# A change to a kernel

A Trainium2 kernel in Tile for eight cores. Each change is traced through the code before it is run; then its result is given, and at the end why.

## The inputs

From the reference program:

~~~python
kernel_name = 'mk_seq_postln_d1_jaxref_r8_4a5c0c'
_drawn_inputs = setup_float32
def setup_float32(seed: int=0):
    np.random.seed(seed)
    _w = jnp.asarray
    def _L0_attn_setup():
        import jax, jax.numpy as jnp
        import numpy as np
        B, T, C, NF = (8, 256, 128, 64)
        EPS = 1e-06
        def mmnorm(x):
            return x / (jnp.max(jnp.abs(x), axis=-1, keepdims=True) + EPS)
        def _scanner(y, x, freq_W, freq_b, out_W, out_b):
            z = jnp.concatenate([y, x], axis=-1)
            f = z @ freq_W + freq_b
            z = jnp.concatenate([jnp.sin(f), jnp.cos(f)], -1) @ out_W + out_b
            return mmnorm(z)
        key = jax.random.key(0)
        ks = jax.random.split(key, 8)
        def w(k, shape, fan_in):
            return jax.random.normal(k, shape, jnp.float32) * (1.0 / np.sqrt(fan_in))
        return {'x': jax.random.normal(ks[0], (B, T, C), jnp.float32), 'attn_W': w(ks[1], (C, 2 * C), C), 'attn_b': jnp.zeros((2 * C,), jnp.float32), 'freq_W': w(ks[2], (2 * C, NF), 2 * C), 'freq_b': jnp.zeros((NF,), jnp.float32), 'out_W': w(ks[3], (2 * NF, C), 2 * NF), 'out_b': jnp.zeros((C,), jnp.float32), 'proj_W': w(ks[4], (C, C), C), 'proj_b': jnp.zeros((C,), jnp.float32), 'identity': jax.random.uniform(ks[5], (C,), jnp.float32)}
    _L0_attn_in = _L0_attn_setup()
    def _L0_ffn_setup():
        import jax, jax.numpy as jnp
        import numpy as np
        TOP_K = 2
        key = jax.random.key(0)
        k1, k2, k3, k4 = jax.random.split(key, 4)
        B, S, H, I, E = (2, 256, 128, 512, 8)
        return {'hidden_states': jax.random.normal(k1, (B, S, H), jnp.float32), 'gate_w': jax.random.normal(k2, (E, H), jnp.float32) * 0.02, 'gate_up_proj': jax.random.normal(k3, (E, 2 * I, H), jnp.float32) * 0.02, 'down_proj': jax.random.normal(k4, (E, H, I), jnp.float32) * 0.02}
    _L0_ffn_in = _L0_ffn_setup()
    _d = {'L0_attn_x': _L0_attn_in['x'], 'L0_attn_attn_W': _L0_attn_in['attn_W'], 'L0_attn_attn_b': _L0_attn_in['attn_b'], 'L0_attn_freq_W': _L0_attn_in['freq_W'], 'L0_attn_freq_b': _L0_attn_in['freq_b'], 'L0_attn_out_W': _L0_attn_in['out_W'], 'L0_attn_out_b': _L0_attn_in['out_b'], 'L0_attn_proj_W': _L0_attn_in['proj_W'], 'L0_attn_proj_b': _L0_attn_in['proj_b'], 'L0_attn_identity': _L0_attn_in['identity'], 'L0_ffn_gate_w': _L0_ffn_in['gate_w'], 'L0_ffn_gate_up_proj': _L0_ffn_in['gate_up_proj'], 'L0_ffn_down_proj': _L0_ffn_in['down_proj']}
    _x0 = _d['L0_attn_x']
    _d['L0_attn_x'] = jax.random.normal(jax.random.fold_in(jax.random.key(0), 1), (8, 512, 128), dtype=_x0.dtype)
    del _x0
    return _d
def setup_float32(seed=0):
    import zlib
    import numpy as np
    out = dict(_drawn_inputs(seed))
    spreads = {'L0_attn_attn_b': (0.0, 0.1),
     'L0_attn_freq_b': (0.0, 0.1),
     'L0_attn_out_b': (0.0, 0.1),
     'L0_attn_proj_b': (0.0, 0.1)}
    factors = {'L0_ffn_gate_w': 7.786, 'L0_ffn_gate_up_proj': 6.804, 'L0_ffn_down_proj': 6.815}
    for name, (base, spread) in spreads.items():
        noise = np.random.default_rng([zlib.crc32(name.encode()), seed]).standard_normal(out[name].shape)
        drawn = base * np.exp(spread * noise) if base else spread * noise
        out[name] = jnp.asarray(drawn.astype(out[name].dtype))
    for name, factor in factors.items():
        out[name] = (out[name] * factor).astype(out[name].dtype)
    return out
def setup_inputs():
    return {k: jnp.asarray(v).astype(jnp.bfloat16) for k, v in setup_float32(0).items()}
~~~

## The kernel

This version passes the check below. Parts that the changes do not touch are left out, as marked.

~~~python
import math
from contextlib import ExitStack
import concourse.bass as bass
import concourse.tile as tile
from concourse import masks, mybir
from concourse.libnrt import (
    PhysicalAddress,
    get_dma_mask_from_physical,
    logical_to_physical_core_id,
)
A = mybir.AluOpType
F = mybir.ActivationFunctionType
DT = mybir.dt
X = mybir.AxisListType.X
INV2PI = 1.0 / (2.0 * math.pi)
TWO_PI = 6.2831845
MAGIC = 12582912.0
SHIFT = 192.0
EPS_MM = 1e-6
EPS_LN = 1e-5
C = 128
T = 512
NCH = 4
# ... lines 24 to 31 stand in the diff
    def add(self, eng, occ, prio, fn, r=(), w=(), alloc=None, lag=0, post=0):
        o = dict(eng=eng, occ=occ, prio=prio, fn=fn, deps=set(), alloc=[alloc] if alloc else [], i=len(self.ops),
                 toks=set(r) | set(w), lag=lag, post=post, start=None)
        for t in r:
            if t in self.writer:
                o["deps"].add(self.writer[t])
        for t in w:
            if t in self.writer:
                o["deps"].add(self.writer[t])
            o["deps"].update(self.readers.get(t, ()))
        for t in r:
            self.readers.setdefault(t, []).append(o["i"])
        for t in w:
            self.writer[t] = o["i"]
            self.readers[t] = []
        o["deps"].discard(o["i"])
# ... lines 48 to 54 stand in the diff
            for t in o["toks"]:
                users.setdefault(t, []).append(o["i"])
        held = {p: [] for p in self.bufs}
        free = {}
        todo = list(self.ops)
        order = []
        while todo:
            best = None
            for o in todo:
# ... lines 64 to 78 left out
                key = (t + o["lag"], o["prio"], o["i"])
# ... lines 80 to 89 left out
        order.sort(key=lambda o: (o["start"], o["i"]))
# ... lines 91 to 101 left out
def kernel(tc, ins, outs):
    nc = tc.nc
    f32, f16, bf16 = DT.float32, DT.float16, DT.bfloat16
    out = outs[0]
    x_d = ins["L0_attn_x"]
    PE = nc.tensor
    with (
        ExitStack() as stack,
        tc.sbuf_pool(name="cst", bufs=1) as cst,
        tc.sbuf_pool(name="stp", bufs=2) as stp,
        tc.sbuf_pool(name="ffn", bufs=6) as fp,
        tc.psum_pool(name="pA", bufs=3) as pA,
# ... lines 114 to 261 stand in the diff
            return t[key]
        def sb(key, shape, dtype=f32, tag=None, pool=None):
# ... lines 264 to 269 stand in the diff
                if g < 2:
                    PE.transpose(ps[:, j, :], gup_n[:, g, j * C : (j + 1) * C], idb[:])
                else:
                    PE.matmul(
                        ps[:, j, :], dn_n[:].rearrange("p (i j) -> p j i", j=4)[:, j, :], jc[:],
                        start=(j == 0), stop=True, skip_group_check=True,
                    )
        def w_act(g, h):
            nc.scalar.copy(
# ... lines 279 to 281 left out
        def share_w():
            for arm in tc.SwitchCoreId([mybir.EngineType.Pool], n=256):
# ... lines 284 to 286 left out
                for r in range(8):
                    ph = phys(arm, r)
                    pa = PhysicalAddress.from_phys(ph, node_id=arm.node_id_4)
                    d = bass.Dst(wT[:, rank], rid=pa.rid, pnc=pa.pnc, write_sem=wsem.sem)
                    mk = get_dma_mask_from_physical(me, ph) if r != rank else 0xFFFF
                    if mk == 0xFFFF:
                        near.append(d)
                    else:
                        far.append(d)
                        fmask |= mk
                cc.remote_dma_fused(
                    [
                        bass.RemoteDMATransfer(dma_engine_mask=fmask, src=bass.Src(wmine[:]), dsts=far),
                        bass.RemoteDMATransfer(dma_engine_mask=0xFFFF & ~fmask, src=bass.Src(wmine[:]), dsts=near),
                    ]
# ... lines 302 to 311 stand in the diff
        def x_pe(h):
            xp = psum(("xp", h), "C", [P, 2, C])
            for c in range(2):
                PE.matmul(xp[:, c], xT[:, (2 * h + c) * P : (2 * h + c + 1) * P], jc[:], start=(c == 0), stop=False, skip_group_check=True)
                PE.matmul(xp[:, c], pbm[:], jc[:], start=False, stop=True, skip_group_check=True)
        pbm = cst.tile([P, P], f16, name="pbm")
        pbf = cst.tile([P, 1], f32, name="pbf")
        pWT = cst.tile([P, C], f16, name="pWT")
        pWc = cst.tile([P, C], f16, name="pWc")
        def pbm_dve():
            nc.vector.tensor_copy(out=pbf[:], in_=pbc[:])
            nc.vector.tensor_scalar(out=pbm[:], in0=id16[:], scalar1=0.0, scalar2=pbf[:], op0=A.mult, op1=A.add)
        def p1_pe():
            PE.transpose(psum(("p1",), "C", [P, C], bf16)[:], pW[:], idb[:])
        def p2_pe():
            PE.matmul(psum(("p2",), "C", [P, C])[:], pWT[:], jc[:], start=True, stop=True)
# ... lines 328 to 347 stand in the diff
        steps = [1, 2, 4, 8, 16, 32, 64, 128, 256]
        ua = lambda k, i: t["u", k, i][:, 0].rearrange("p h f -> p (h f)")
        ub = lambda k, i: t["u", k, i][:, 1].rearrange("p h f -> p (h f)")
        rot = lambda k, i: t["dg", k, i]
        def f_bias(k, c, n):
            f = psum(("f", k, c), "B", [P, P])
            w = min(n, P)
            rhs = fones[:, P - w : 2 * P - w] if c * P < n else fones[:, P : 2 * P]
            PE.matmul(f[:], fblf, rhs, start=True, stop=False, skip_group_check=True)
        def f_mm(k, c, lo, hi, lhsT, rhs):
            PE.matmul(t["f", k, c][:, lo:hi], lhsT(), rhs(), start=False, stop=False, skip_group_check=True)
        def f_sub(k, c):
            neg = nid16 if k == 0 else nidb
            PE.matmul(t["f", k, c][:], neg[:], t["kk", k, c][:], start=False, stop=True, skip_group_check=True)
        def round_f(k, c):
            if k == 0:
                kk = sb(("kk", k, c), [P, P], f16, f"kf{c}", stp)
# ... lines 365 to 368 left out
                nc.scalar.copy(out=sb(("kk", k, c), [P, P], bf16, f"kk{c}", stp)[:], in_=t["f", k, c][:])
        def a_sin(k, c):
            sc = sb(("sc", k, c), [P, P], f16, f"sc{c}", stp)
            nc.scalar.activation(sc[:], t["f", k, c][:], F.Sin, scale=TWO_PI)
        def z_bias(k, c, w):
            zu = psum(("zu", k, c), "A", [P, 256])
            PE.matmul(zu[:, 0:w], one0[:], brow[:, 0:w], start=True, stop=False, skip_group_check=True)
        def z_mm(k, c, w):
            PE.matmul(t["zu", k, c][:, 0:w], t["sc", k, c][:], rzu[:, 0:w], start=False, stop=True, skip_group_check=True)
# ... lines 378 to 387 left out
        def a_u(k, c):
            u = sb(("u", k, c), [P, 2, 2, 64], f16, f"u{c}", stp)
            uin = t["zu", k, c][:, C:256].rearrange("p (a f) -> p a f", a=2).unsqueeze(2).broadcast_to([P, 2, 2, 64])
            nc.scalar.copy(out=u[:], in_=uin)
        def d_dg(k, c):
            dg = sb(("dg", k, c), [P, P], f16, f"dg{c}", stp)
            nc.vector.tensor_scalar(out=dg[:], in0=id16[:], scalar1=t["r", k, c][:], scalar2=None, op0=A.mult)
        O = dict(fb=14, fm=-5, kk=-24, K=-6, sin=8, zb=-25, z=0, max=20, me=29, r=1, u=-13, dg=-24)
        G = dict(fb=0, zb=100, max=60, u=150, dg=30)
        for k, n in enumerate(steps):
            last = k == len(steps) - 1
# ... lines 399 to 411 stand in the diff
                    if n < P:
                        if c > 0:
                            mms.append((0, n, lambda j=j, c=c: ua(j, c - 1), lambda j=j, c=c, n=n: rot(j, c - 1)[:, P - n : P], src(c - 1)))
                        mms.append((n, P, lambda j=j, c=c: ua(j, c), lambda j=j, c=c, n=n: rot(j, c)[:, 0 : P - n], src(c)))
                    elif c >= n // P:
                        i = c - n // P
                        mms.append((0, P, lambda j=j, i=i: ua(j, i), lambda j=j, i=i: rot(j, i)[:], src(i)))
                    mms.append((0, P, lambda j=j, c=c: ub(j, c), lambda j=j, c=c: rot(j, c)[:], src(c)))
                for lo, hi, l, r_, rd in mms:
                    S.add("pe", MM(hi - lo), pr + O["fm"], lambda k=k, c=c, a=(lo, hi, l, r_): f_mm(k, c, *a), r=rd, w=[f])
                if k == 0:
# ... lines 423 to 434 stand in the diff
                if not last:
                    S.add("act", 264, pr + O["u"], lambda k=k, c=c: a_u(k, c), r=[zu, ("m", k, c)], w=[("u", k, c)], lag=G["u"])
# ... lines 437 to 448 stand in the diff
            nc.vector.tensor_scalar(out=dst, in0=src, scalar1=t[("rs",) + key][:], scalar2=None, op0=A.mult)
        def zT_bias(c):
            PE.matmul(psum(("zT", c), "B", [P, P])[:], brow[:, 0:C], one0[:], start=True, stop=False)
        def zT_mm(c):
            PE.matmul(t["zT", c][:], rzu[:, 0:C], t["sc", L, c][:], start=False, stop=True)
        def d_y(c):
            nc.vector.tensor_tensor(
                out=sb(("yT", c), [P, P], f16)[:], in0=t["zT", c][:], in1=vT[:, c * P : (c + 1) * P], op=A.mult
            )
        def h_mm(c):
# ... lines 459 to 482 stand in the diff
            PE.matmul(lx[:, 0:E], tv, gwT[:], start=True, stop=True, skip_group_check=True)
# ... lines 484 to 518 stand in the diff
            ps = psum(("gu"[s], h, e, jj), "AB"[s], [P, 2, HT])
            for j2 in range(2):
                PE.matmul(ps[:, j2, :], wT[:, e, s * 4 + jj * 2 + j2, :], x1T[:, tk], start=(j2 == 0), stop=True, skip_group_check=True)
        def a_silu(h, e, jj):
            nc.scalar.activation(sb(("s", h, e, jj), [P, 2, HT], bf16)[:], t["g", h, e, jj][:], F.Silu)
        def d_hh(h, e, jj):
            nc.vector.tensor_tensor(
                out=sb(("hh", h, e, jj), [P, 2, HT], bf16)[:], in0=t["u", h, e, jj][:], in1=t["s", h, e, jj][:], op=A.mult
            )
        def down(h, e, jj):
            if jj == 0:
                psum(("y", h, e), "C", [P, 2, C])
            y, hh = t["y", h, e], t["hh", h, e, jj]
            for j2 in range(2):
                for b in range(2):
                    PE.matmul(
                        y[:, b], hh[:, j2].rearrange("k (p b) -> k b p", b=2)[:, b, :],
                        wT[:, e, 8 + jj * 2 + j2, :],
                        start=(jj == 0 and j2 == 0 and b == 0), stop=(jj == 1 and j2 == 1), skip_group_check=True,
                    )
# ... lines 539 to 550 stand in the diff
                rank = arm.logical % 8
                root = phys(arm, 0)
                pa = PhysicalAddress.from_phys(root, node_id=arm.node_id_4)
                if rank == 0:
                    total = sum(
                        bin(get_dma_mask_from_physical(phys(arm, r), root)).count("1") for r in range(1, 8)
                    )
                    cc.wait_inc(hsem[h], total, acquire=[recv[h][:]])
                else:
                    cc.remote_dma(
                        recv[h][:, rank - 1], o_sb[h][:], remote_sem=hsem[h], pid=pa.pnc, routing_id=pa.rid,
# ... lines 562 to 566 left out
        for h in range(2):
            for e in range(E):
                for jj in range(2):
# ... lines 570 to 574 left out
                    S.add("dve", 602, pr, lambda a=(h, e, jj): d_hh(*a), r=[("u", h, e, jj), ("s", h, e, jj)], w=[("hh", h, e, jj)], post=50, alloc=("hh", ("hh", h, e, jj)))
                    y = ("y", h, e)
                    S.add("pe", 264, pr, lambda a=(h, e, jj): down(*a), r=[("hh", h, e, jj)], w=[y], alloc=("C", y) if jj == 0 else None)
                for b in range(2):
                    acc, ce = ("acc", h, b), ("ce", h, b)
                    if b == 0 or e == E - 1:
                        S.add("dve", 263, pr, lambda a=(h, e, b): d_acc(*a), r=[y, ce], w=[acc])
                    else:
                        S.add("act", 251, pr, lambda a=(h, e, b): a_t(*a), r=[y, ce], w=[("t", h, e)])
# ... lines 584 to 592 stand in the diff
            S.issue()
~~~

## The check

Each version is built for the chip and then run in the instruction-level simulator with its race detector on. The run must end, and the outputs must be finite and agree with the reference within bounds. A version can fail by a data race, a semaphore race, a deadlock, NaN or inf, wrong values, a read of memory that it has not written, or a refusal by the build. The simulator fills memory that was never written with NaN and refuses most reads of bytes that still belong to an earlier tile. Tile gives a tile its slot at its first write; tiles of one tag take their slots in the order in which the code first writes them, while other ready work may be reordered; a deadlock over slots is found when the kernel is built. The race detector takes semaphore waits and drains, with what follows from them, as order. Queue order serves between TensorE's matmuls and transposes, except in the row-tile case below; on another engine it does not order a compute instruction's write after an earlier compute instruction's read, whatever the distance. It also counts as data races, when nothing orders them, two engines on one PSUM bank and 32-partition quadrant, reads included; two matmuls from different row tiles of one tiling mode into one bank and quadrant; and two Pool instructions in which different Q7 cores both read or both write the same 16 partitions, the cores being counted from each operand's start partition. A wait on an engine's compute instruction covers its earlier compute instructions. Most reads of SBUF or PSUM bytes last written under another tensor's name are refused, padding included.

## Change 1, to the kernel above

~~~diff
--- before.py
+++ after.py
@@ -24,8 +24,8 @@
 E = 8
 P = 128
 class Order:
-    POST = {"pe": 196, "dve": 150, "act": 190, "pool": 75}
-    SELF = {"pe": 0, "dve": 125, "act": 150, "pool": 75}
+    POST = {"pe": 196, "dve": 150, "act": 165, "pool": 75}
+    SELF = {"pe": 0, "dve": 127, "act": 150, "pool": 75}
     def __init__(self, bufs):
         self.ops, self.bufs = [], bufs
         self.writer, self.readers = {}, {}
@@ -48,7 +48,7 @@
         self.ops.append(o)
     def end(self, d, eng):
         d = self.ops[d]
-        return d["start"] + d["occ"] + (self.SELF if d["eng"] == eng else self.POST)[d["eng"]] + d["post"]
+        return d["start"] + d["occ"] + (self.SELF if d["eng"] == eng else self.POST).get(d["eng"], 0) + d["post"]
     def run(self):
         users = {}
         for o in self.ops:
@@ -114,148 +114,41 @@
         tc.psum_pool(name="pB", bufs=3) as pB,
         tc.psum_pool(name="pC", bufs=2) as pC,
     ):
-        ACT, SP = mybir.EngineType.Activation, mybir.EngineType.SP
+        S = Order({"A": 3, "B": 3, "C": 2, "s": 6, "hh": 6})
+        t = {}
+        def load(eng, key, dst, src, arrival):
+            eng.dma_start(out=dst, in_=src)
+            S.add("dma_" + key, arrival, 0, lambda: None, w=[("in", key)])
         x_tok = cst.tile([P, NCH, C], bf16, name="x_tok")
         xv = x_d[0].rearrange("(c p) d -> p c d", p=P)
-        nc.sync.dma_start(out=x_tok[:, 0:2], in_=xv[:, 0:2])
         aW = cst.tile([P, 2 * C], bf16, name="aW")
-        nc.scalar.dma_start(out=aW[:], in_=ins["L0_attn_attn_W"][:, :])
-        nc.sync.dma_start(out=x_tok[:, 2:4], in_=xv[:, 2:4])
         oW = cst.tile([P, C], bf16, name="oW")
-        nc.scalar.dma_start(out=oW[:], in_=ins["L0_attn_out_W"][:, :])
         fW = cst.tile([P, 2, 64], bf16, name="fW")
-        nc.sync.dma_start(
-            out=fW[:], in_=ins["L0_attn_freq_W"][:, :].rearrange("(a p) f -> p a f", p=P)
+        ab = cst.tile([P, 2], bf16, name="ab")
+        zcol = cst.tile([P, 2], bf16, name="zcol")
+        fbrow = cst.tile([1, 64], bf16, name="fbrow")
+        gup_n = cst.tile([P, 2, 4 * C], bf16, name="gup_n")
+        dn_n = cst.tile([P, 4 * P], bf16, name="dn_n")
+        pW = cst.tile([P, C], bf16, name="pW")
+        pbc = cst.tile([P, 1], bf16, name="pbc")
+        gw = cst.tile([E, C], bf16, name="gw")
+        load(nc.sync, "x0", x_tok[:, 0:2], xv[:, 0:2], 2500)
+        load(nc.scalar, "aW", aW[:], ins["L0_attn_attn_W"][:, :], 2900)
+        load(nc.sync, "fW", fW[:], ins["L0_attn_freq_W"][:, :].rearrange("(a p) f -> p a f", p=P), 3100)
+        load(nc.scalar, "oW", oW[:], ins["L0_attn_out_W"][:, :], 3400)
+        load(nc.sync, "id", zcol[:, 1:2], ins["L0_attn_identity"][:].unsqueeze(1), 3500)
+        load(nc.scalar, "ab", ab[:], ins["L0_attn_attn_b"][:].rearrange("(a p) -> p a", p=P), 3800)
+        load(nc.sync, "fb", fbrow[:], ins["L0_attn_freq_b"][:].unsqueeze(0), 3900)
+        load(nc.scalar, "ob", zcol[:, 0:1], ins["L0_attn_out_b"][:].unsqueeze(1), 4200)
+        load(nc.sync, "x1", x_tok[:, 2:4], xv[:, 2:4], 4500)
+        load(
+            nc.sync, "gup", gup_n[:],
+            ins["L0_ffn_gate_up_proj"][0].rearrange("(s p j) h -> p s (j h)", s=2, p=P), 6500,
         )
-        ab = cst.tile([P, 2], bf16, name="ab")
-        nc.gpsimd.dma_start(
-            out=ab[:], in_=ins["L0_attn_attn_b"][:].rearrange("(a p) -> p a", p=P)
-        )
-        zcol = cst.tile([P, 2], bf16, name="zcol")
-        nc.gpsimd.dma_start(out=zcol[:, 0:1], in_=ins["L0_attn_out_b"][:].unsqueeze(1))
-        nc.gpsimd.dma_start(out=zcol[:, 1:2], in_=ins["L0_attn_identity"][:].unsqueeze(1))
-        fbrow = cst.tile([P, 64], bf16, name="fbrow")
-        nc.vector.memset(fbrow[:], 0.0)
-        nc.sync.dma_start(out=fbrow[0:1, :], in_=ins["L0_attn_freq_b"][:].unsqueeze(0))
-        nc.scalar.dma_start(out=fbrow[32:33, :], in_=ins["L0_attn_freq_b"][:].unsqueeze(0))
-        browb = cst.tile([1, C], bf16, name="browb")
-        nc.sync.dma_start(out=browb[:], in_=ins["L0_attn_out_b"][:].unsqueeze(0))
-        gup_n = cst.tile([P, 2, 4 * C], bf16, name="gup_n")
-        nc.sync.dma_start(
-            out=gup_n[:],
-            in_=ins["L0_ffn_gate_up_proj"][0].rearrange("(s p j) h -> p s (j h)", s=2, p=P),
-        )
-        dn_n = cst.tile([P, 4 * P], bf16, name="dn_n")
-        nc.sync.dma_start(out=dn_n[:], in_=ins["L0_ffn_down_proj"][0])
-        pW = cst.tile([P, C], bf16, name="pW")
-        nc.sync.dma_start(out=pW[:], in_=ins["L0_attn_proj_W"][:, :])
-        pbc = cst.tile([P, 1], bf16, name="pbc")
-        nc.sync.dma_start(out=pbc[:], in_=ins["L0_attn_proj_b"][:].unsqueeze(1))
-        gw = cst.tile([E, C], bf16, name="gw")
-        nc.sync.dma_start(out=gw[:], in_=ins["L0_ffn_gate_w"][:, :])
-        id16 = cst.tile([P, P], f16, name="id16")
-        masks.make_identity(nc, id16[:])
-        idb = cst.tile([P, P], bf16, name="idb")
-        nc.vector.tensor_copy(out=idb[:], in_=id16[:])
-        nid16 = cst.tile([P, P], f16, name="nid16")
-        nc.vector.tensor_scalar(
-            out=nid16[:], in0=id16[:], scalar1=-1.0, scalar2=None, op0=A.mult
-        )
-        jc = cst.tile([P, P], f16, name="jc")
-        nc.vector.tensor_scalar(
-            out=jc[:], in0=id16[:], scalar1=-1.0 / C, scalar2=None, op0=A.add
-        )
-        nidb = cst.tile([P, P], bf16, name="nidb")
-        nc.vector.tensor_copy(out=nidb[:], in_=nid16[:])
-        nhalf = cst.tile([P, 1], f32, name="nhalf")
-        nc.vector.memset(nhalf[:], -0.5)
-        warm = cst.tile([P, 1], f32, name="warm")
-        nc.scalar.activation(warm[:], nhalf[:], F.Silu)
-        one0 = cst.tile([P, P], f16, name="one0")
-        nc.vector.memset(one0[:], 0.0)
-        nc.vector.memset(one0[0:1, :], 1.0)
-        fones = cst.tile([P, 2 * P], f16, name="fones")
-        nc.vector.memset(fones[:], 0.0)
-        nc.vector.memset(fones[0:1, :], 1.0)
-        nc.vector.memset(fones[32:33, :], 1.0)
-        nc.vector.memset(fones[64:65, 0:P], 1.0)
-        nc.vector.memset(fones[96:97, :], 1.0)
-        zl = cst.tile([P, P], f16, name="zl")
-        nc.vector.memset(zl[:], 0.0)
-        brow = cst.tile([P, 256], f16, name="brow")
-        nc.vector.memset(brow[:], 0.0)
-        fbl = cst.tile([P, 2, 64], f16, name="fbl")
-        nc.vector.memset(fbl[:], 0.0)
-        recv = [cst.tile([P, E - 1, 2, C], bf16, name=f"recv{h}") for h in range(2)]
-        for h in range(2):
-            nc.gpsimd.memset(recv[h][:], 0.0)
-        wT = cst.tile([P, E, 12, P], bf16, name="wT")
-        wd = cst.tile([P, 2, 2, 64], f16, name="wd")
-        for h in range(2):
-            nc.vector.tensor_scalar(
-                out=wd[:, :, h, :], in0=fW[:], scalar1=INV2PI, scalar2=None, op0=A.mult
-            )
-        wab = cst.tile([P, 2, 64], f16, name="wab")
-        nc.vector.tensor_copy(out=wab[:], in_=wd[:, :, 0, :])
-        wabf = wab[:].rearrange("p a f -> p (a f)")
-        abf = cst.tile([P, 2], f32, name="abf")
-        nc.vector.tensor_copy(out=abf[:], in_=ab[:])
-        nc.vector.tensor_copy(out=zl[:, 0:1], in_=zcol[:, 0:1])
-        nc.vector.tensor_copy(out=zl[:, 64:65], in_=zcol[:, 1:2])
-        xT = cst.tile([P, T], bf16, name="xT")
-        qT = cst.tile([P, T], f16, name="qT")
-        for h in range(2):
-            hs = slice(h * 256, h * 256 + 256)
-            xT_ps = pC.tile([P, 256], bf16, name=f"xT_ps{h}", tag="c")
-            for c in range(2):
-                PE.transpose(xT_ps[:, c * P : (c + 1) * P], x_tok[:, h * 2 + c, :], idb[:])
-            nc.vector.tensor_copy(out=xT[:, hs], in_=xT_ps[:])
-            q_ps = pB.tile([P, 256], f32, name=f"q_ps{h}", tag="f")
-            PE.matmul(q_ps[:], aW[:, 0:C], xT[:, hs], start=True, stop=True)
-            nc.scalar.activation(qT[:, hs], q_ps[:], F.Identity, bias=abf[:, 0:1])
-        b_ps = pA.tile([P, P], f32, name="b_ps", tag="zu")
-        PE.matmul(b_ps[:], zl[:], wabf, start=True, stop=True)
-        fbf = cst.tile([P, 2, 64], f32, name="fbf")
-        for h in range(2):
-            nc.vector.tensor_scalar(
-                out=fbf[:, h, :], in0=fbrow[:], scalar1=INV2PI, scalar2=0.25 * h,
-                op0=A.mult, op1=A.add,
-            )
-        fbh = cst.tile([P, 2, 64], f16, name="fbh")
-        nc.vector.tensor_copy(out=fbh[:], in_=fbf[:])
-        nc.vector.tensor_copy(out=fbl[0:1], in_=fbh[0:1])
-        nc.vector.tensor_sub(out=fbl[32:33], in0=fbf[32:33], in1=fbh[32:33])
-        nc.vector.tensor_copy(
-            out=fbl[64:65], in_=b_ps[64:65, 0:64].unsqueeze(1).broadcast_to([1, 2, 64])
-        )
-        nc.vector.memset(fbl[96:97], SHIFT)
-        fblf = fbl[:].rearrange("p a f -> p (a f)")
-        nc.vector.tensor_copy(out=brow[0:1, 0:C], in_=browb[:])
-        nc.vector.tensor_copy(out=brow[0:1, C:256], in_=b_ps[0:1, :])
-        oWT_ps = pC.tile([P, P], bf16, name="oWT_ps", tag="c")
-        PE.transpose(oWT_ps[:], oW[:], idb[:])
-        oWT = cst.tile([P, P], f16, name="oWT")
-        nc.vector.tensor_copy(out=oWT[:], in_=oWT_ps[:])
-        rzu = cst.tile([P, 256], f16, name="rzu")
-        nc.vector.tensor_copy(out=rzu[:, 0:C], in_=oW[:])
-        m_ps = pC.tile([P, P], f32, name="m_ps", tag="c")
-        PE.matmul(m_ps[:], oWT[:], wabf, start=True, stop=True)
-        nc.vector.tensor_copy(out=rzu[:, C:256], in_=m_ps[:])
-        vT = cst.tile([P, T], f32, name="vT")
-        xpb = cst.tile([P, NCH, C], f32, name="xpb")
-        gwT = cst.tile([P, E], bf16, name="gwT")
-        wmine = cst.tile([P, 12, P], bf16, name="wmine")
-        def phys(arm, r):
-            return logical_to_physical_core_id(arm.logical - arm.logical % 8 + r, arm.node_id_4, trn_type="TRN2")
-        cc = stack.enter_context(
-            tc.collective(
-                replica_groups=[list(range(8))],
-                shared_outs=[wT[:], recv[0][:], recv[1][:]], sems=3,
-            )
-        )
-        wsem, *hsem = cc.sems
-        S = Order({"A": 3, "B": 3, "C": 2, "s": 6, "hh": 6})
-        t = {}
+        load(nc.sync, "dn", dn_n[:], ins["L0_ffn_down_proj"][0], 7500)
+        load(nc.sync, "pW", pW[:], ins["L0_attn_proj_W"][:, :], 8200)
+        load(nc.sync, "pb", pbc[:], ins["L0_attn_proj_b"][:].unsqueeze(1), 8800)
+        load(nc.sync, "gw", gw[:], ins["L0_ffn_gate_w"][:, :], 9400)
         def psum(key, pool, shape, dtype=f32):
             p, tag = {"A": (pA, "zu"), "B": (pB, "f"), "C": (pC, "c")}[pool]
             t[key] = p.tile(shape, dtype, name="_".join(map(str, key)), tag=tag)
@@ -264,6 +157,109 @@
             t[key] = (pool or fp).tile(shape, dtype, name="_".join(map(str, key)), tag=tag or str(key[0]))
             return t[key]
         MM = lambda n: n * 0.515
+        id16 = cst.tile([P, P], f16, name="id16")
+        idb = cst.tile([P, P], bf16, name="idb")
+        nid16 = cst.tile([P, P], f16, name="nid16")
+        nidb = cst.tile([P, P], bf16, name="nidb")
+        jc = cst.tile([P, P], f16, name="jc")
+        nhalf = cst.tile([P, 1], f32, name="nhalf")
+        warm = cst.tile([P, 1], f32, name="warm")
+        one0 = cst.tile([P, P], f16, name="one0")
+        fones = cst.tile([P, 2 * P], f16, name="fones")
+        zl = cst.tile([P, P], f16, name="zl")
+        brow = cst.tile([P, 256], f16, name="brow")
+        fbl = cst.tile([P, 2, 64], f16, name="fbl")
+        xr = [cst.tile([P, C + 1], f32, name=f"xr{c}") for c in range(NCH)]
+        recv = [cst.tile([P, E - 1, 2, C], bf16, name=f"recv{h}") for h in range(2)]
+        wT = cst.tile([P, E, 12, P], bf16, name="wT")
+        wd = cst.tile([P, 2, 2, 64], f16, name="wd")
+        abf = cst.tile([P, 2], f32, name="abf")
+        xT = cst.tile([P, T], bf16, name="xT")
+        qT = cst.tile([P, T], f16, name="qT")
+        fbf = cst.tile([1, 2, 64], f32, name="fbf")
+        oWT = cst.tile([P, P], f16, name="oWT")
+        rzu = cst.tile([P, 256], f16, name="rzu")
+        vT = cst.tile([P, T], f32, name="vT")
+        xpb = cst.tile([P, NCH, C], f32, name="xpb")
+        gwT = cst.tile([P, E], bf16, name="gwT")
+        wmine = cst.tile([P, 12, P], bf16, name="wmine")
+        V = nc.vector
+        def dve(occ, fn, r=(), w=(), prio=-100, **k):
+            S.add("dve", occ, prio, fn, r=r, w=w, **k)
+        S.add("pool", 500, -100, lambda: masks.make_identity(nc, id16[:]), w=[("id",)], post=100)
+        for h in range(2):
+            S.add("pool", 1521, -90, lambda h=h: nc.gpsimd.memset(recv[h][:], 0.0), r=[("id",)], w=[("recv", h)])
+        dve(10, lambda: V.memset(nhalf[:], -0.5), w=[("nhalf",)])
+        S.add("act", 1400, -100, lambda: nc.scalar.activation(warm[:], nhalf[:], F.Silu), r=[("nhalf",)])
+        dve(141, lambda: V.memset(fbl[:], 0.0), w=[("fbl0",)])
+        dve(141, lambda: V.memset(fbl[96:97], SHIFT), r=[("fbl0",)], w=[("fbl96",)])
+        dve(74, lambda: V.memset(zl[:], 0.0), w=[("zl0",)])
+        dve(141, lambda: V.memset(brow[:], 0.0), w=[("brow0",)])
+        dve(141, lambda: V.memset(fones[:], 0.0), w=[("fo0",)])
+        for i, (row, sl) in enumerate(((0, slice(0, 256)), (32, slice(0, 256)), (64, slice(0, P)), (96, slice(0, 256)))):
+            dve(200, lambda row=row, sl=sl: V.memset(fones[row : row + 1, sl], 1.0), r=[("fo0",)], w=[("fones", i)])
+        fones_r = [("fones", i) for i in range(4)]
+        dve(74, lambda: V.memset(one0[:], 0.0), w=[("o0",)])
+        dve(141, lambda: V.memset(one0[0:1, :], 1.0), r=[("o0",)], w=[("one0",)])
+        dve(102, lambda: V.tensor_copy(out=idb[:], in_=id16[:]), r=[("id",)], w=[("idb",)])
+        dve(102, lambda: V.tensor_scalar(out=nid16[:], in0=id16[:], scalar1=-1.0, scalar2=None, op0=A.mult), r=[("id",)], w=[("nid",)])
+        dve(102, lambda: V.tensor_copy(out=nidb[:], in_=nid16[:]), r=[("nid",)], w=[("nidb",)], prio=-40)
+        dve(102, lambda: V.tensor_scalar(out=jc[:], in0=id16[:], scalar1=-1.0 / C, scalar2=None, op0=A.add), r=[("id",)], w=[("jc",)], prio=-30)
+        for c in range(NCH):
+            dve(10, lambda c=c: V.memset(xr[c][:, C : C + 1], math.sqrt(EPS_LN * C)), w=[("xr1", c)], prio=-30)
+        dve(240, lambda: V.tensor_scalar(
+            out=wd[:], in0=fW[:].unsqueeze(2).broadcast_to([P, 2, 2, 64]), scalar1=INV2PI, scalar2=None, op0=A.mult),
+            r=[("in", "fW")], w=[("wd",)])
+        wabf = wd[:, :, 0, :]
+        dve(70, lambda: V.tensor_copy(out=zl[:, 64:65], in_=zcol[:, 1:2]), r=[("in", "id"), ("zl0",)], w=[("zl", 1)])
+        dve(70, lambda: V.tensor_copy(out=zl[:, 0:1], in_=zcol[:, 0:1]), r=[("in", "ob"), ("zl0",)], w=[("zl", 0)])
+        dve(70, lambda: V.tensor_copy(out=abf[:], in_=ab[:]), r=[("in", "ab")], w=[("abf",)])
+        for h in range(2):
+            dve(102, lambda h=h: V.tensor_scalar(
+                out=fbf[:, h, :], in0=fbrow[:], scalar1=INV2PI, scalar2=0.25 * h, op0=A.mult, op1=A.add),
+                r=[("in", "fb")], w=[("fbf", h)])
+        dve(135, lambda: V.tensor_copy(out=fbl[0:1], in_=fbf[:]), r=[("fbf", 0), ("fbf", 1), ("fbl0",)], w=[("fblh",)])
+        dve(202, lambda: V.tensor_sub(out=fbl[32:33], in0=fbf[:], in1=fbl[0:1]), r=[("fblh",)], w=[("fbll",)])
+        def b_pe():
+            b = psum(("b",), "A", [P, 256])
+            PE.matmul(b[:, 0:C], zl[:], wabf, start=True, stop=True, skip_group_check=True)
+            PE.matmul(b[:, C : 2 * C], zl[:], id16[:], start=False, stop=True, skip_group_check=True)
+        S.add("pe", 220, -100, b_pe, r=[("zl", 0), ("zl", 1), ("wd",), ("id",)], w=[("b",)], alloc=("A", ("b",)))
+        dve(198, lambda: V.tensor_copy(
+            out=fbl[64:65], in_=t["b",][64:65, 0:64].unsqueeze(1).broadcast_to([1, 2, 64])), r=[("b",), ("fbl0",)], w=[("fbli",)])
+        S.add("act", 158, -100, lambda: nc.scalar.copy(out=brow[0:1, 0:C], in_=t["b",][0:1, C : 2 * C]), r=[("b",), ("brow0",), ("fbli",)], w=[("brow", 0)])
+        S.add("act", 158, -100, lambda: nc.scalar.copy(out=brow[0:1, C : 2 * C], in_=t["b",][0:1, 0:C]), r=[("b",), ("brow0",), ("fbli",)], w=[("brow", 1)])
+        brow_r = [("brow", 0), ("brow", 1), ("one0",)]
+        fblf = fbl[:].rearrange("p a f -> p (a f)")
+        fbl_r = [("fblh",), ("fbll",), ("fbli",), ("fbl96",)] + fones_r
+        def xT_pe(h):
+            ps = psum(("xp_", h), "C", [P, 256], bf16)
+            for c in range(2):
+                PE.transpose(ps[:, c * P : (c + 1) * P], x_tok[:, h * 2 + c, :], idb[:])
+        def q_pe(h):
+            PE.matmul(psum(("q", h), "B", [P, 256])[:], aW[:, 0:C], xT[:, h * 256 : h * 256 + 256], start=True, stop=True)
+        for h in range(2):
+            hs = slice(h * 256, h * 256 + 256)
+            S.add("pe", 214, -100 + h, lambda h=h: xT_pe(h), r=[("in", f"x{h}"), ("idb",)], w=[("xp_", h)], alloc=("C", ("xp_", h)))
+            S.add("dve", 331, -100 + h, lambda h=h, hs=hs: V.tensor_copy(out=xT[:, hs], in_=t["xp_", h][:]), r=[("xp_", h)], w=[("xT", h)])
+            S.add("pe", 213, -100 + h, lambda h=h: q_pe(h), r=[("xT", h), ("in", "aW")], w=[("q", h)], alloc=("B", ("q", h)))
+            S.add("act", 358, -100 + h, lambda h=h, hs=hs: nc.scalar.activation(qT[:, hs], t["q", h][:], F.Identity, bias=abf[:, 0:1]),
+                  r=[("q", h), ("abf",)], w=[("qT", h)])
+        S.add("pe", 107, -80, lambda: PE.transpose(psum(("oWp",), "C", [P, P], bf16)[:], oW[:], idb[:]), r=[("in", "oW"), ("idb",)], w=[("oWp",)], alloc=("C", ("oWp",)))
+        S.add("act", 158, -80, lambda: nc.scalar.copy(out=oWT[:], in_=t["oWp",][:]), r=[("oWp",)], w=[("oWT",)])
+        dve(102, lambda: V.tensor_copy(out=rzu[:, 0:C], in_=oW[:]), r=[("in", "oW")], w=[("rzu", 0)], prio=-80)
+        S.add("pe", 107, -80, lambda: PE.matmul(psum(("mp",), "C", [P, P])[:], oWT[:], wabf, start=True, stop=True), r=[("oWT",), ("wd",)], w=[("mp",)], alloc=("C", ("mp",)))
+        S.add("act", 158, -80, lambda: nc.scalar.copy(out=rzu[:, C:256], in_=t["mp",][:]), r=[("mp",)], w=[("rzu", 1)])
+        rzu_r = [("rzu", 0), ("rzu", 1)]
+        def phys(arm, r):
+            return logical_to_physical_core_id(arm.logical - arm.logical % 8 + r, arm.node_id_4, trn_type="TRN2")
+        cc = stack.enter_context(
+            tc.collective(
+                replica_groups=[list(range(8))],
+                shared_outs=[wT[:], recv[0][:], recv[1][:]], sems=3,
+            )
+        )
+        wsem, *hsem = cc.sems
         def w_pe(g):
             ps = psum(("tw", g), "C", [P, 4, P], bf16 if g < 2 else f32)
             for j in range(4):
@@ -302,10 +298,10 @@
                 )
             cc.wait_inc(wsem, 64, acquire=[wT[:]])
         for g in range(3):
-            S.add("pe", 264, 12, lambda g=g: w_pe(g), w=[("tw", g)], alloc=("C", ("tw", g)), lag=200)
+            S.add("pe", 264, 12, lambda g=g: w_pe(g), r=[("in", "gup" if g < 2 else "dn"), ("idb",), ("jc",)], w=[("tw", g)], alloc=("C", ("tw", g)), lag=200)
             for h in range(2):
                 S.add("act", 264, 12, lambda g=g, h=h: w_act(g, h), r=[("tw", g)], w=[("wm", g, h)], lag=100)
-        S.add("pool", 400, 12, share_w, r=[("wm", g, h) for g in range(3) for h in range(2)], w=[("wT",)], post=6000)
+        S.add("pool", 400, 12, share_w, r=[("recv", 0), ("recv", 1)] + [("wm", g, h) for g in range(3) for h in range(2)], w=[("wT",)], post=6000)
         def v_pe(h):
             v_ps = psum(("v_ps", h), "C", [P, 256])
             PE.matmul(v_ps[:], aW[:, C : 2 * C], xT[:, h * 256 : h * 256 + 256], start=True, stop=True)
@@ -328,20 +324,20 @@
         def g_pe():
             PE.transpose(psum(("gwp",), "C", [P, E], bf16)[:], gw[:], idb[0:E, 0:E])
         for h in range(2):
-            S.add("pe", 132, 30, lambda h=h: v_pe(h), w=[("v_ps", h)], alloc=("C", ("v_ps", h)), lag=200)
+            S.add("pe", 132, 30, lambda h=h: v_pe(h), r=[("xT", h), ("in", "aW")], w=[("v_ps", h)], alloc=("C", ("v_ps", h)), lag=200)
             S.add("act", 358, 30, lambda h=h: nc.scalar.activation(
                 vT[:, h * 256 : h * 256 + 256], t["v_ps", h][:], F.Identity, bias=abf[:, 1:2]),
                 r=[("v_ps", h)], w=[("vT", h)], lag=100)
-        S.add("dve", 260, 31, pbm_dve, w=[("pbm",)], lag=100)
-        for h in range(2):
-            S.add("pe", 264, 40, lambda h=h: x_pe(h), r=[("pbm",)], w=[("xp", h)], alloc=("C", ("xp", h)), lag=200)
+        S.add("dve", 260, 31, pbm_dve, r=[("in", "pb"), ("id",)], w=[("pbm",)], lag=100)
+        for h in range(2):
+            S.add("pe", 264, 40, lambda h=h: x_pe(h), r=[("pbm",), ("xT", h), ("jc",)], w=[("xp", h)], alloc=("C", ("xp", h)), lag=200)
             S.add("act", 264, 40, lambda h=h: nc.scalar.copy(out=xpb[:, h * 2 : h * 2 + 2], in_=t["xp", h][:]),
                 r=[("xp", h)], w=[("xpb", h)], lag=100)
-        S.add("pe", 66, 50, p1_pe, w=[("p1",)], alloc=("C", ("p1",)), lag=200)
+        S.add("pe", 66, 50, p1_pe, r=[("in", "pW"), ("idb",)], w=[("p1",)], alloc=("C", ("p1",)), lag=200)
         S.add("act", 158, 50, lambda: nc.scalar.copy(out=pWT[:], in_=t["p1",][:]), r=[("p1",)], w=[("pWT",)], lag=100)
-        S.add("pe", 66, 50, p2_pe, r=[("pWT",)], w=[("p2",)], alloc=("C", ("p2",)), lag=200)
+        S.add("pe", 66, 50, p2_pe, r=[("pWT",), ("jc",)], w=[("p2",)], alloc=("C", ("p2",)), lag=200)
         S.add("act", 158, 50, lambda: nc.scalar.copy(out=pWc[:], in_=t["p2",][:]), r=[("p2",)], w=[("pWc",)], lag=100)
-        S.add("pe", 66, 55, g_pe, w=[("gwp",)], alloc=("C", ("gwp",)), lag=200)
+        S.add("pe", 66, 55, g_pe, r=[("in", "gw"), ("idb",)], w=[("gwp",)], alloc=("C", ("gwp",)), lag=200)
         S.add("act", 90, 55, lambda: nc.scalar.copy(out=gwT[:], in_=t["gwp",][:]), r=[("gwp",)], w=[("gwT",)], lag=100)
         wa2 = wd[:, 0].rearrange("p h f -> p (h f)")
         wb2 = wd[:, 1].rearrange("p h f -> p (h f)")
@@ -399,13 +395,13 @@
             for c in range(NCH):
                 pr = 3 * k + c
                 f = ("f", k, c)
-                S.add("pe", 66, pr + O["fb"], lambda k=k, c=c, n=n: f_bias(k, c, n), w=[f], alloc=("B", f), lag=G["fb"])
+                S.add("pe", 66, pr + O["fb"], lambda k=k, c=c, n=n: f_bias(k, c, n), r=fbl_r, w=[f], alloc=("B", f), lag=G["fb"])
                 mms = []
                 cs = lambda i: slice(i * P, (i + 1) * P)
                 if k == 0:
                     lo = 1 if c == 0 else 0
-                    mms.append((0, P, lambda: wb2, lambda c=c: qT[:, cs(c)], []))
-                    mms.append((lo, P, lambda: wa2, lambda c=c, lo=lo: qT[:, c * P + lo - 1 : c * P + P - 1], []))
+                    mms.append((0, P, lambda: wb2, lambda c=c: qT[:, cs(c)], [("qT", c // 2), ("wd",)]))
+                    mms.append((lo, P, lambda: wa2, lambda c=c, lo=lo: qT[:, c * P + lo - 1 : c * P + P - 1], [("qT", c // 2), ("qT", max(c - 1, 0) // 2), ("wd",)]))
                 else:
                     j = k - 1
                     src = lambda i: [("u", j, i), ("dg", j, i)]
@@ -423,12 +419,12 @@
                     S.add("dve", 198, pr + O["kk"], lambda k=k, c=c: round_f(k, c), r=[f], w=[("kk", k, c)], post=50)
                 else:
                     S.add("act", 158, pr + O["kk"], lambda k=k, c=c: round_f(k, c), r=[f], w=[("kk", k, c)])
-                S.add("pe", 66, pr + O["K"], lambda k=k, c=c: f_sub(k, c), r=[("kk", k, c)], w=[f])
+                S.add("pe", 66, pr + O["K"], lambda k=k, c=c: f_sub(k, c), r=[("kk", k, c), ("nid",), ("nidb",)], w=[f])
                 S.add("act", 158, pr + O["sin"], lambda k=k, c=c: a_sin(k, c), r=[f], w=[("sc", k, c)])
                 w = C if last else 256
                 zu = ("zu", k, c)
-                S.add("pe", MM(w), pr + O["zb"], lambda k=k, c=c, w=w: z_bias(k, c, w), w=[zu], alloc=("A", zu), lag=G["zb"])
-                S.add("pe", MM(w), pr + O["z"], lambda k=k, c=c, w=w: z_mm(k, c, w), r=[("sc", k, c)], w=[zu])
+                S.add("pe", MM(w), pr + O["zb"], lambda k=k, c=c, w=w: z_bias(k, c, w), r=brow_r, w=[zu], alloc=("A", zu), lag=G["zb"])
+                S.add("pe", MM(w), pr + O["z"], lambda k=k, c=c, w=w: z_mm(k, c, w), r=[("sc", k, c)] + rzu_r, w=[zu])
                 S.add("dve", 198, pr + O["max"], lambda k=k, c=c: d_max(k, c), r=[zu], w=[("m", k, c)], lag=G["max"])
                 S.add("dve", 69, pr + O["me"], lambda k=k, c=c: d_me(k, c), r=[("m", k, c)], w=[("me", k, c)])
                 S.add("dve", 75, pr + O["r"], lambda k=k, c=c: d_r(k, c), r=[("me", k, c)], w=[("r", k, c)])
@@ -437,12 +433,10 @@
                     S.add("dve", 163, pr + O["dg"], lambda k=k, c=c: d_dg(k, c), r=[("r", k, c)], w=[("dg", k, c)], lag=G["dg"])
         L = len(steps) - 1
         x1T = cst.tile([P, T], f16, name="x1T")
-        def d_sq(key, src):
+        def a_sq(key, src):
             v = sb(("ve",) + key, [P, 1], f32, "ve")
-            j = sb(("jk",) + key, [P, C], f32, "jk")
-            nc.vector.tensor_tensor_reduce(
-                out=j[:], in0=src, in1=src, scale=1.0 / C, scalar=EPS_LN, op0=A.mult, op1=A.add, accum_out=v[:]
-            )
+            j = sb(("jk",) + key, [P, C + 1], bf16, "jk")
+            nc.scalar.activation(j[:], src, F.Square, scale=1.0 / math.sqrt(C), accum_out=v[:])
         def g_pow(key):
             nc.gpsimd.tensor_tensor(sb(("rs",) + key, [P, 1], f32, "rs")[:], t[("ve",) + key][:], nhalf[:], A.pow)
         def d_scale(key, dst, src):
@@ -459,24 +453,24 @@
             PE.matmul(psum(("h", c), "A", [P, C])[:], t["yT", c][:], pWc[:], start=True, stop=True)
         def d_xr(c):
             nc.vector.scalar_tensor_tensor(
-                out=sb(("xr", c), [P, C])[:], in0=t["h", c][:], scalar=t["r", L, c][:], in1=xpb[:, c],
+                out=xr[c][:, 0:C], in0=t["h", c][:], scalar=t["r", L, c][:], in1=xpb[:, c],
                 op0=A.mult, op1=A.add,
             )
         def x_T(c):
-            PE.transpose(psum(("xt", c), "C", [P, P], f16)[:], t["x1", c][:], id16[:])
+            PE.transpose(psum(("xt", c), "A", [P, P], f16)[:], t["x1", c][:], id16[:])
         for c in range(NCH):
             pr = 100 + c
-            S.add("pe", 66, pr, lambda c=c: zT_bias(c), w=[("zT", c)], alloc=("B", ("zT", c)), lag=60)
+            S.add("pe", 66, pr, lambda c=c: zT_bias(c), r=brow_r + [("kk", L, c)], w=[("zT", c)], alloc=("B", ("zT", c)), lag=60)
             S.add("pe", 66, pr, lambda c=c: zT_mm(c), r=[("sc", L, c)], w=[("zT", c)])
             S.add("dve", 202, pr, lambda c=c: d_y(c), r=[("zT", c), ("vT", c // 2)], w=[("yT", c)], post=50)
             S.add("pe", 66, pr, lambda c=c: h_mm(c), r=[("yT", c), ("pWc",)], w=[("h", c)], alloc=("A", ("h", c)))
             S.add("dve", 263, pr, lambda c=c: d_xr(c), r=[("h", c), ("r", L, c), ("xpb", c // 2)], w=[("xr", c)])
-            S.add("dve", 200, pr, lambda c=c: d_sq(("a", c), t["xr", c][:]), r=[("xr", c)], w=[("ve", c)])
+            S.add("act", 320, pr, lambda c=c: a_sq(("a", c), xr[c][:]), r=[("xr", c), ("xr1", c)], w=[("ve", c)])
             S.add("pool", 505, pr, lambda c=c: g_pow(("a", c)), r=[("ve", c)], w=[("rs", c)])
-            S.add("dve", 196, pr, lambda c=c: d_scale(("a", c), sb(("x1", c), [P, C], f16)[:], t["xr", c][:]), r=[("rs", c), ("xr", c)], w=[("x1", c)])
-            S.add("pe", 66, pr, lambda c=c: x_T(c), r=[("x1", c)], w=[("xt", c)], alloc=("C", ("xt", c)))
+            S.add("dve", 196, pr, lambda c=c: d_scale(("a", c), sb(("x1", c), [P, C], f16)[:], xr[c][:, 0:C]), r=[("rs", c), ("xr", c)], w=[("x1", c)])
+            S.add("pe", 66, pr, lambda c=c: x_T(c), r=[("x1", c)], w=[("xt", c)], alloc=("A", ("xt", c)))
             S.add("act", 158, pr, lambda c=c: nc.scalar.copy(out=x1T[:, c * P : (c + 1) * P], in_=t["xt", c][:]), r=[("xt", c)], w=[("x1T", c)])
-        ces, accs = {}, {}
+        ces, accs, lxs = {}, {}, {}
         def l_mm(h, b):
             tv = x1T[:, h * 256 : h * 256 + 256].rearrange("k (p b) -> k b p", b=2)[:, b, :]
             lx = psum(("lx", h, b), "C", [P, E + C])
@@ -484,35 +478,37 @@
             PE.matmul(lx[:, E : E + C], tv, jc[:], start=False, stop=True, skip_group_check=True)
         def d_m8(h, b):
             m8 = sb(("m8", h, b), [P, 8])
-            nc.vector.max(out=m8[:], in_=t["lx", h, b][:, 0:E])
+            nc.vector.max(out=m8[:], in_=lxs[h, b][:, 0:E])
         def d_ns(h, b):
             m8 = t["m8", h, b]
             nc.vector.tensor_scalar(
                 out=sb(("ns", h, b), [P, 1])[:], in0=m8[:, 0:1], scalar1=m8[:, 1:2], scalar2=-0.5, op0=A.add, op1=A.mult
             )
         def a_th(h, b):
-            nc.scalar.activation(sb(("th", h, b), [P, E])[:], t["lx", h, b][:, 0:E], F.Tanh, bias=t["ns", h, b][:])
-        def a_acc(h, b):
-            accs[h, b] = cst.tile([P, C], f32, name=f"acc{h}{b}")
-            nc.scalar.copy(out=accs[h, b][:], in_=t["lx", h, b][:, E : E + C])
+            nc.scalar.activation(sb(("th", h, b), [P, E])[:], lxs[h, b][:, 0:E], F.Tanh, bias=t["ns", h, b][:])
+        def a_lx(h, b):
+            w = lxs[h, b] = cst.tile([P, E + C + 1], f32, name=f"lxs{h}{b}")
+            nc.scalar.copy(out=w[:, 0 : E + C], in_=t["lx", h, b][:])
+            accs[h, b] = w[:, E : E + C]
+            nc.gpsimd.memset(w[:, E + C : E + C + 1], math.sqrt(EPS_LN * C))
         def d_sg(h, b):
             nc.vector.tensor_scalar(out=sb(("sg", h, b), [P, E])[:], in0=t["th", h, b][:], scalar1=0.5, scalar2=0.5, op0=A.mult, op1=A.add)
         def d_ce(h, b):
             ces[h, b] = cst.tile([P, E], f32, name=f"ce{h}{b}")
             nc.vector.scalar_tensor_tensor(
-                out=ces[h, b][:], in0=t["lx", h, b][:, 0:E], scalar=t["m8", h, b][:, 1:2], in1=t["sg", h, b][:], op0=A.is_ge, op1=A.mult
+                out=ces[h, b][:], in0=lxs[h, b][:, 0:E], scalar=t["m8", h, b][:, 1:2], in1=t["sg", h, b][:], op0=A.is_ge, op1=A.mult
             )
         for h in range(2):
             for b in range(2):
                 pr = 110 + 2 * h + b
                 lx = ("lx", h, b)
                 S.add("pe", 80, pr, lambda h=h, b=b: l_mm(h, b), r=[("x1T", 2 * h), ("x1T", 2 * h + 1), ("gwT",)], w=[lx], alloc=("C", lx))
-                S.add("dve", 80, pr, lambda h=h, b=b: d_m8(h, b), r=[lx], w=[("m8", h, b)])
+                S.add("act", 165, pr, lambda h=h, b=b: a_lx(h, b), r=[lx], w=[("lxs", h, b), ("acc", h, b)])
+                S.add("dve", 73, pr, lambda h=h, b=b: d_m8(h, b), r=[("lxs", h, b)], w=[("m8", h, b)])
                 S.add("dve", 130, pr, lambda h=h, b=b: d_ns(h, b), r=[("m8", h, b)], w=[("ns", h, b)])
-                S.add("act", 170, pr, lambda h=h, b=b: a_th(h, b), r=[lx, ("ns", h, b)], w=[("th", h, b)])
-                S.add("act", 158, pr, lambda h=h, b=b: a_acc(h, b), r=[lx, ("th", h, b)], w=[("acc", h, b)])
+                S.add("act", 170, pr, lambda h=h, b=b: a_th(h, b), r=[("lxs", h, b), ("ns", h, b)], w=[("th", h, b)])
                 S.add("dve", 70, pr, lambda h=h, b=b: d_sg(h, b), r=[("th", h, b)], w=[("sg", h, b)])
-                S.add("dve", 138, pr, lambda h=h, b=b: d_ce(h, b), r=[lx, ("sg", h, b), ("m8", h, b), ("acc", h, b)], w=[("ce", h, b)])
+                S.add("dve", 138, pr, lambda h=h, b=b: d_ce(h, b), r=[("lxs", h, b), ("sg", h, b), ("m8", h, b)], w=[("ce", h, b)])
         HT = T // 2
         def up_mm(h, e, jj, s):
             tk = slice(h * HT, (h + 1) * HT)
@@ -539,12 +535,12 @@
         def d_acc(h, e, b):
             acc, ce = accs[h, b], ces[h, b]
             nc.vector.scalar_tensor_tensor(
-                out=acc[:], in0=t["y", h, e][:, b], scalar=ce[:, e : e + 1], in1=acc[:], op0=A.mult, op1=A.add
+                out=acc[:], in0=t["y", h, e][:, b], scalar=ce[:, e : e + 1], in1=acc, op0=A.mult, op1=A.add
             )
         def a_t(h, e, b):
             nc.scalar.activation(sb(("t", h, e), [P, C])[:], t["y", h, e][:, b], F.Copy, scale=ces[h, b][:, e : e + 1])
         def g_acc(h, e, b):
-            nc.gpsimd.tensor_tensor(accs[h, b][:], accs[h, b][:], t["t", h, e][:], A.add)
+            nc.gpsimd.tensor_tensor(accs[h, b], accs[h, b], t["t", h, e][:], A.add)
         o_sb = [cst.tile([P, 2, C], bf16, name=f"o_sb{h}") for h in range(2)]
         def send(h):
             for arm in tc.SwitchCoreId([mybir.EngineType.Pool], n=256):
@@ -584,9 +580,9 @@
                         S.add("pool", 409, pr, lambda a=(h, e, b): g_acc(*a), r=[("t", h, e)], w=[acc])
             pr = 200 + (h * E + E) * 10
             for b in range(2):
-                S.add("dve", 200, pr, lambda h=h, b=b: d_sq(("b", h, b), accs[h, b][:]), r=[("acc", h, b)], w=[("ve", h, b)])
+                S.add("act", 320, pr, lambda h=h, b=b: a_sq(("b", h, b), lxs[h, b][:, E:]), r=[("acc", h, b)], w=[("ve", h, b)])
                 S.add("pool", 505, pr, lambda h=h, b=b: g_pow(("b", h, b)), r=[("ve", h, b)], w=[("rs", h, b)])
-                S.add("dve", 196, pr, lambda h=h, b=b: d_scale(("b", h, b), o_sb[h][:, b], accs[h, b][:]), r=[("rs", h, b), ("acc", h, b)], w=[("o", h, b)])
+                S.add("dve", 196, pr, lambda h=h, b=b: d_scale(("b", h, b), o_sb[h][:, b], accs[h, b]), r=[("rs", h, b), ("acc", h, b)], w=[("o", h, b)])
             S.add("pool", 400, pr, lambda h=h: send(h), r=[("o", h, 0), ("o", h, 1)])
         S.run()
         with tc.manual_schedule(engines={mybir.EngineType.PE, mybir.EngineType.Activation, mybir.EngineType.DVE, mybir.EngineType.Pool}):
~~~

### Trace

1. The diff in order.
 - `Order`: POST and SELF constants change, and `end` uses `.get(d["eng"], 0)`.
 - Setup: every load goes through `load`, which adds a scheduling op "dma_<key>". `fbrow` and `fbf` shrink to one partition; `browb`, `wab` and `fbh` go.
 - All setup compute becomes `S.add` ops. `xp_`, `oWp` and `mp` use tag C, `q` uses B, `b` uses A. The `recv` memsets move behind `tc.collective`.
 - Consumers gain read tokens. `share_w` gains `("recv", h)`.
 - `d_sq` becomes ScalarE `a_sq` over 129 columns, with constant columns in `xr[c]` and `lxs`.
 - `x_T` moves to tag A. Router logits are copied to `lxs`; `accs` becomes a slice of it.

2. Order model. The sort key is `(o["start"], o["i"])`, and a reader starts no earlier than its writer's `end`. A DMA op has occ 2500 or more and post 0, so its consumers come later. Lines 64 to 78 and 80 to 89 are left out. Tile derives real semaphores from issue order, so the danger is a reader without a token issued ahead of its writer. Each read needs that check.

3. Reads against tokens. `w_pe` reads gup or dn, idb, jc: all listed. `x_pe` lists pbm, xT, jc. `p1`, `p2` and `g_pe` list theirs. `f_bias` takes four fbl tokens and four fones tokens; zeroed rows precede through `fbl0` and `fo0`. `f_mm` at k=0, c=2 reads columns 255 to 383 and lists `("qT", 1)` and `("qT", 0)`; c=0 uses lo=1, columns 0 to 126. `z_bias` has brow and one0; `z_mm` has rzu.

4. One gap: the vT activation reads `abf[:, 1:2]` but lists only `r=[("v_ps", h)]`. Can it be issued before the abf copy? x0 arrives at 2500, so `xT_pe(0)` runs 2500 to 2714 and is visible at 2910. The xT copy takes 331 and is visible at 3391. `q_pe(0)` takes PE 3391 to 3604, then the oW transpose runs 3604 to 3711 (its key has no lag), then `v_pe(0)` at 3711. Its end is 3711+132+196 = 4039, so the vT activation starts no sooner than that. The abf copy needs `in ab` at 3800; DVE has wd until about 3481, rzu until 3583 and zl until 3653, so it starts near 3800. The abf write is issued about 240 earlier, and Tile then adds the wait. Even without the oW transpose first, v_ps would be ready at 3604+328 = 3932, still later. The gap is harmless here.

5. Bias rows. `b[:, 0:C]` starts the bank; `b[:, C:2C]` uses `start=False`. The Trainium skill's PSUM page says the first matmul clears the bits of the whole bank on its quadrants, so the second overwrites its own clear columns. Row 0 is out_b times W and, through id16, out_b itself; row 64 is identity times W. `brow[0:1, 0:C]` takes columns 128 to 255 and `brow[0:1, C:2C]` takes 0 to 127, matching the old layout. `fbl[32:33] = fbf - fbl[0:1]` has both inputs at partition 0, the same quadrant, and `fblh` precedes. The rounding residue is right.

6. Operand shapes. `wabf = wd[:, :, 0, :]` is [128,2,64] with step 128 between a values, against a 128-column output. Both have 128 free elements in the order (a, f), so values line up. Does the builder refuse unequal dimension counts? No printed line shows such a check, and the hardware takes multi-step moving patterns. This stays a small risk. The wd source has free dims (2, 2 with step 0, 64), like `uin` in `a_u`.

7. LayerNorm. `F.Square` with scale 1/sqrt(128) and a column of sqrt(EPS·128) sums to mean(x²)+EPS. The junk output is bf16, but `accum_out=v[:]` is fp32, and the skill's activation-table page says the accumulator adds fp32 results. `xr[c][:, C:C+1]` is memset under `xr1`, which `a_sq` lists; `d_xr` writes columns 0 to 127. All 129 columns are written under that name.

8. `lxs` is 8+128+1 = 137 columns. ACT writes 0 to 135, and `nc.gpsimd.memset(w[:, E + C : E + C + 1], ...)` writes 136 in the same issue step. `a_sq` reads `[:, E:]`, 129 columns, after both, with Tile's waits. `d_max`, `a_th` and `d_ce` read SBUF after `("lxs", h, b)`. The PSUM slot lx now has one reader, so the old shared-bank ordering is no longer needed. `acc` in `in1=acc` and `accs[h, b]` are already access patterns.

9. Slots. `b`, `h`, `xt` and `zu` share tag A with three buffers; each `psum` letter agrees with its `alloc` letter. `zT_bias` gains `("kk", L, c)`, which only delays its claim on B. Every allocation that `Order` models (`A`, `B`, `C`, `s` and `hh`) starts after the old tile's users in the single issue order, so no cycle of slots forms among these.

10. `recv`. The memsets now follow collective entry. Can a peer's remote write to core 0 meet the memset? A peer reaches `send` only after `wait_inc(wsem, 64)`, which needs core 0's `share_w`. That op lists `("recv", 0)` and `("recv", 1)`, so it follows the memsets on Pool. Completion is a finer question: consecutive Pool instructions are not a barrier in the skill's GPSIMD page, and the list token gives only issue order. `share_w` also needs `("wm", 2, h)`, after dn at 7500, while the memsets end near 3700. How the collective signals readiness of `shared_outs` is not printed, so no failure can be derived, yet this is the weakest ordering in the change.

11. Other items. `make_identity` moves into the manually ordered region; its engine inside is not printed, and later readers are tracked by Tile. `fbrow` needs no memset, since its DMA fills all [1,64]. SBUF use does not grow.

12. Weighing. No certain fault emerged: the missing abf token is covered by the 3800 against about 4040 start times, and the arithmetic agrees. The riskiest new access is the `recv` memset after collective entry, closed as far as shown by `r=[("recv", 0), ("recv", 1)]` on `share_w`; a data race there is the main alternative, with a builder refusal of the 3-D moving operand behind it. The forecast is a pass.

Verdict before the run: it passes the check (chance of passing: 69 in 100).

### Result

The version failed with a data race.

~~~text
concourse.bass_interp.WorkerRaceCondition: Worker process crashed during simulation: 1 (exit code 1)
Worker 1 raised bass_rust.RaceCondition: Multi-core race on recv0_154: prior op issued by core 0, current op issued by core 2 (detected on core 0)
WRITE(recv0_154) without proper synchronization with prior op WRITE(recv0_154) which is core 0 Pool instruction #8, but this WRITE is only synchronized with core 0 Pool instructions through #7.
Prior Instruction I-192 :  PL Memset wait:S[DMAHOSTGEN0_88]>=16 out=[dt.bfloat16@recv0_154_set:[[1792, 128], [1, 1792]]] mode=Const constant=0  layer=timed_kernel
Current Instruction I-1855 :  PL RemoteDMAHostgenTriggerAnt wait:S[monotonic_255]>=R[Pool_monotonic_255_cnt] out=[dt.bfloat16@recv0_154_set+256:[[1792, 128], [1, 256]]] in=[dt.bfloat16@o_sb0_176_set:[[256, 128], [1, 256]]] local_sem_update=SyncUpdate(sync_type='semaphore', id=118, ant_name='DMAHOSTGEN2_88', update_mode='sem-add-imm', update_value=16, update_reg=None) dma_engine_masks=[65535] alu_ops=[0] n_srcs=[1] n_dsts=[1] dst_core_ids=[4] dst_routing_ids=[0] dst_write_sems=[102] dst_write_sem_names=['collective_1_88'] src_core_ids=[256] src_read_sems=[256] src_read_sem_names=['']  layer=tim [cut]
Prior Instruction Traceback:
File "kernel.py", line 589, in kernel
S.issue()
File "kernel.py", line 94, in issue
o["fn"]()
File "kernel.py", line 191, in <lambda>
S.add("pool", 1521, -90, lambda h=h: nc.gpsimd.memset(recv[h][:], 0.0), r=[("id",)], w=[("recv", h)])
Current Instruction Traceback:
File "kernel.py", line 589, in kernel
S.issue()
File "kernel.py", line 94, in issue
o["fn"]()
F
~~~

## Trying a fix

The message sets core 0's `nc.gpsimd.memset(recv[h][:], 0.0)`, Pool instruction #8 (I-192), against core 2's send of `o_sb0` into `recv0` (I-1855), ordered only after core 0's Pool instructions through #7. Both the instruction text and the last traceback are cut. The change moved the memset from before `tc.collective` into an `S.add` op run by `S.issue()`. What orders a peer's write after core 0's own use of `recv`, likely a readiness signal at entry, therefore no longer covers it. Step 10 saw this access, but step 12 took `share_w`'s `("recv", h)` tokens as closing it; they give Pool issue order, not completion. `recv1` has the same slip. A repair must put both memsets before entry. `send` is too late, since its arm on core 0 only declares the count.

~~~diff
--- before.py
+++ after.py
@@ -187,7 +187,9 @@
         def dve(occ, fn, r=(), w=(), prio=-100, **k):
             S.add("dve", occ, prio, fn, r=r, w=w, **k)
-        S.add("pool", 500, -100, lambda: masks.make_identity(nc, id16[:]), w=[("id",)], post=100)
-        for h in range(2):
-            S.add("pool", 1521, -90, lambda h=h: nc.gpsimd.memset(recv[h][:], 0.0), r=[("id",)], w=[("recv", h)])
+        masks.make_identity(nc, id16[:])
+        S.add("pool", 500, -100, lambda: None, w=[("id",)], post=100)
+        for h in range(2):
+            nc.gpsimd.memset(recv[h][:], 0.0)
+            S.add("pool", 1521, -90, lambda: None, r=[("id",)], w=[("recv", h)])
         dve(10, lambda: V.memset(nhalf[:], -0.5), w=[("nhalf",)])
         S.add("act", 1400, -100, lambda: nc.scalar.activation(warm[:], nhalf[:], F.Silu), r=[("nhalf",)])
~~~

Both memsets are again emitted before `tc.collective`, as in the passing kernel, so its entry covers them and no local write of `recv` follows. The identity is emitted first, and the order model keeps the same times and tokens, so every other instruction keeps its place. No tile or semaphore is added. The remaining risk is a fault hidden behind this race, such as wrong values in the new layer norm or bias rows; steps 5 and 7 make that unlikely. Chance of passing: 88 in 100.

The patched version passed the check.

The run confirms that memsets before the collective's entry end the race, for `recv1` too, and that the check finds no second fault behind it; the patched version was not run on a chip. The try's sentence that a repair must put both memsets before entry is too strict: a wait on their completion before core 0's weight transfer would also order each peer's send after them, since that send's data depends on `wT`. It does not prove the reading of the entry as a readiness signal. The patch cures the fault by restoring the missing order. Given up is the placing of identity and memsets by `S.issue()`; moving the identity was not tested alone. No further place shows the slip.

## Why change 1 failed

The deciding rule is that a peer's remote write must be ordered after the completion of this core's own earlier write to the same buffer, as the message itself demands. Before the change the entry gave that order, because the memsets stood above it. The later path cannot replace it: the weight transfer reads `wmine` and writes `wT`, so it has no dependence that waits for a write of `recv`.

On a chip only the checker objects: the schedule ends the memsets near 3717, while `share_w` needs `dn` at 7500 and core 2's send comes later still.

The trace in hindsight. Step 10 went wrong in its conclusion. It found the right pair, wrote "the list token gives only issue order", and still closed with "no failure can be derived"; step 12 then called that same token the closing line.

The before and after positions were enough to keep the suspicion open. The old memset stood above `stack.enter_context(tc.collective(...))`; the new one was a lambda run by `S.issue()` far below it.

Step 10 also said a peer reaches `send` only after `wait_inc(wsem, 64)`. By default that call holds no engine; later uses of `wT` wait. The peer's send is delayed through its `o_sb` data, which depends on `wT`, and that still says nothing of core 0's memset.

The arithmetic in step 4 and the memsets' end near 3700 in step 10 recount correctly. Step 4's "One gap" undercounts: `g_pow` reads `nhalf` and lists only its `ve` token, which is harmless because the `nhalf` memset heads the DVE list. Step 8 wrote `d_max` where the reader of `lxs` is `d_m8`.

To carry over. When a local write to a collective's `shared_outs` buffer moves from before the collective's entry to after it, look for a wait on that write's completion on the path to each peer's remote write. A scheduler's issue order does not supply one.
